# A change to a kernel

A Trainium2 kernel in raw Bass. Each change is traced through the code before it is run; then its result is given, and at the end why.

## The inputs

The reference program's inputs, by name, type and shape:

~~~text
x: float32 [4, 1024, 256]
ctx_1024: float32 [4, 77, 256]
mask_Bx1xSxS2_ff0: float32 [4, 1, 1024, 77]
L0_xattn_ln1_g: float32 [256]
L0_xattn_ln1_b: float32 [256]
L0_xattn_ln2_g: float32 [256]
L0_xattn_ln2_b: float32 [256]
L0_xattn_ln3_g: float32 [256]
L0_xattn_ln3_b: float32 [256]
L0_xattn_a1_wq: float32 [256, 256]
L0_xattn_a1_wk: float32 [256, 256]
L0_xattn_a1_wv: float32 [256, 256]
L0_xattn_a1_wo: float32 [256, 256]
L0_xattn_a1_bo: float32 [256]
L0_xattn_a2_wq: float32 [256, 256]
L0_xattn_a2_wk: float32 [256, 256]
L0_xattn_a2_wv: float32 [256, 256]
L0_xattn_a2_wo: float32 [256, 256]
L0_xattn_a2_bo: float32 [256]
L0_xattn_ff_w1: float32 [256, 2048]
L0_xattn_ff_b1: float32 [2048]
L0_xattn_ff_w2: float32 [1024, 256]
L0_xattn_ff_b2: float32 [256]
L0_xattn_d_q1: float32 [1]
L0_xattn_d_k1: float32 [1]
L0_xattn_d_v1: float32 [1]
L0_xattn_d_w1: float32 [1]
L0_xattn_d_q2: float32 [1]
L0_xattn_d_k2: float32 [1]
L0_xattn_d_v2: float32 [1]
L0_xattn_d_w2: float32 [1]
L1_xattn_ln1_w: float32 [256]
L1_xattn_ln2_w: float32 [256]
L1_xattn_Wq: float32 [256, 1024]
L1_xattn_Wk: float32 [256, 256]
L1_xattn_Wv: float32 [256, 256]
L1_xattn_Wo: float32 [1024, 256]
L1_xattn_Wgate: float32 [256, 1024]
L1_xattn_Wup: float32 [256, 1024]
L1_xattn_Wdown: float32 [1024, 256]
~~~

## The kernel

This version passes the check below. Parts that the changes do not touch are left out, as marked.

~~~python
from contextlib import ExitStack
import concourse.bass as bass
from concourse import mybir
F32 = mybir.dt.float32
BF16 = mybir.dt.bfloat16
I8 = mybir.dt.int8
I16 = mybir.dt.int16
F16 = mybir.dt.float16
U8 = mybir.dt.uint8
ALU = mybir.AluOpType
ACT = mybir.ActivationFunctionType
AX = mybir.AxisListType
B, S, D, M = 4, 1024, 256, 77
T = B * S
H = 16
DH = 16
HD, KV = 64, 4
P = 128
DC = D // P
CH = 256
NT = CH // P
U = T // CH
PARTS = S // CH
LEAD = PARTS
FF = 1024
FC = FF // P
HP = 80
HALF = 8 * HP
KT = S // P
ROWT = H * NT
AHEAD = 2
LAG = 5
SLOTS = 4
QW = 4 * M
BM = B * M
EXP_TANH_SET = 0
LN_EPS, RMS_EPS = 1e-5, 1e-6
PRE_ITEMS = [("tr", "A", 0.6, 0, None), ("q", "A", 1.9, 1.2, "tr"), ("k", "A", 1.9, 0, "tr"), ("v", "A", 1.9, 0, "tr")]
LOW_ITEMS = (
# ... lines 40 to 43 left out
HIGH_ITEMS = (
# ... lines 45 to 51 left out
BEHIND = {("high", "down"): ("low", "g", 0.1)}
ITEMS = {"pre": PRE_ITEMS, "low": LOW_ITEMS, "high": HIGH_ITEMS}
STARTS = {"pre": 2.0, "low": 2.0 * LAG + 3.5, "high": 0.5}
BANKS = 3
US_PER_HALF = 1.85
PAIR_GAP = 2.0
def item(items, name, n=0):
    return [i for i, x in enumerate(items) if x[0] == name][n]
def places(end):
    lo, hi = 0.1, 4.0
    for _ in range(30):
# ... lines 63 to 65 left out
        def ready(c):
# ... lines 67 to 69 left out
            if after:
                at_best = at[c][max(j for j in range(i) if ITEMS[c][j][0] == after)][1] + gap
            if name == "sc2" and i % 2 == item(LOW_ITEMS, "sc2") % 2 and ITEMS[c][i - 1][0] == "sc2":
                at_best = at[c][i - 1][1] + PAIR_GAP
            if (c, name) in BEHIND:
                other, group, gap = BEHIND[c, name]
                last = max(j for j, x in enumerate(ITEMS[other]) if x[0] == group)
                at_best = max(at_best, at[other][last][1] + gap if len(at[other]) > last else float("inf"))
            return max(at_best, at[c][-1][1] if i else 0.0, free[len(order) % BANKS])
        while any(len(at[c]) < len(ITEMS[c]) for c in ITEMS):
            able = {c: max(t, ready(c)) for c in ITEMS if len(at[c]) < len(ITEMS[c])}
            soon = min(able.values())
            left = lambda c: sum(x[2] for x in ITEMS[c][len(at[c]):])
            c = max((c for c in able if able[c] <= soon + 0.1), key=left)
            i = len(at[c])
            stop = able[c] + ITEMS[c][i][2] / US_PER_HALF * rate
# ... lines 86 to 91 left out
AT, ORDER = places(2 * ROWT - 1.5)
def banks(chains):
    out, last = {}, {}
    for k, (c, i) in enumerate(ORDER):
        if c in chains:
            out[c, i] = (k % BANKS, last.get(k % BANKS))
            last[k % BANKS] = (c, i)
    return out
def emptied(chain, engine, i):
    return sum(x[1] == engine for x in ITEMS[chain][:i + 1])
class Beside:
    def __init__(self, *parts):
        self.parts = [[float("-inf"), part] for part in parts]
    def until(self, half):
        while self.parts:
            part = min(self.parts, key=lambda x: x[0])
            if part[0] > half:
                break
            part[0] = next(part[1], None)
            if part[0] is None:
                self.parts.remove(part)
    def rest(self):
        self.until(float("inf"))
class Count:
    def __init__(self, sem, per, taken):
        self.sem, self.per, self.taken = sem, per, taken
    def wait(self, eng, u, k):
        eng.wait_ge(self.sem, u * self.per + (self.per + k))
        if eng.engine in (mybir.EngineType.Pool, mybir.EngineType.SP):
            self.plain(eng)
    def plain(self, eng):
        eng.sem_inc(self.taken, 1)
def xattn_pair(nc, a, out):
    ctx = ExitStack()
    with ctx:
        def sb(name, shape, dt):
            return ctx.enter_context(nc.sbuf_tensor(name, shape, dt))
        def pb(name, shape, dt):
            return ctx.enter_context(nc.psum_tensor(name, shape, dt))
        def sem(name):
            return ctx.enter_context(nc.semaphore(name))
        taken = sem("taken")
        counts = []
        def count(name, per):
            counts.append(Count(sem(name), per, taken))
            return counts[-1]
        def dram(name, shape, dt):
            return nc.dram_tensor(name, shape, dt, kind="Internal").ap()
        q_dram = dram("q_dram", (B, H, 32, S), BF16)
        k_dram = dram("k_dram", (B, H, 32, S), BF16)
        v_dram = dram("v_dram", (T, D), F16)
        k2_dram = dram("k2_dram", (B, P, 4 * QW), BF16)
        v2_dram = dram("v2_dram", (B, H * HP, P), BF16)
        k1_dram = dram("k1_dram", (B, P, 2 * KV * 2 * M), F32)
        vw_dram = dram("vw_dram", (B, H * HP, D), F32)
        def weight(name, rows, cols):
            return sb(name + "_sb", [P, rows // P, cols], F32)
        wq, wk, wv, wo = (weight("a1_w" + x, D, D) for x in "qkvo")
        wq2, wo2 = weight("a2_wq", D, D), weight("a2_wo", D, D)
        w1, w2 = weight("ff_w1", D, 2 * FF), weight("ff_w2", FF, D)
        Wq = weight("Wq", D, H * HD)
        Wgate, Wup, Wdown = weight("Wgate", D, FF), weight("Wup", D, FF), weight("Wdown", FF, D)
        ident = sb("ident", [P, P], F32)
        identb = sb("identb", [P, P], BF16)
        cols = sb("cols", [P, 8, DC], F32)
        b1c = sb("b1c", [P, 2 * FC], F32)
        rows = sb("rows", [P, 3, D], F32)
        raw = sb("raw", [P, 8], F32)
        inv = sb("inv", [P, 8], F32)
        der = sb("der", [P, 8], F32)
        DQ1, DK1, DV1, DW1, DQ2, DK2, DV2, DW2 = range(8)
        AL1, OSC1, AL2, OSC2 = range(4)
        minus1 = sb("minus1", [P, 1], F32)
        eps_half = sb("eps_half", [P, B], F32)
        QM = sb("QM", [P, 4, CH], BF16)
        KC = sb("KC", [P, 4, S], BF16)
        VB = sb("VB", [P, KT, D], F16)
        negmax = sb("negmax", [P, ROWT], F32)
        ebias = sb("ebias", [P, ROWT], F32)
        rowsum = sb("rowsum", [P, ROWT], F32)
        rowden = sb("rowden", [P, ROWT], F32)
        rowinv = sb("rowinv", [P, ROWT], F32)
        E = sb("E", [P, 2, S], F32)
        Pn = sb("Pn", [P, 2, S], I16)
        PT = sb("PT", [P, SLOTS, KT, CH], I16)
        OS = sb("OS", [P, CH], F32)
        oT = sb("oT", [P, DC, CH], F32)
        xa = sb("xa", [P, NT, D], F32)
        haT = sb("haT", [P, DC, CH], F32)
        sta = sb("sta", [P, NT, 6], F32)
        mva = sb("mva", [P, NT, 2], F32)
        rsa = sb("rsa", [P, NT], F32)
        q8 = sb("q8", [P, 2, 2 * CH], I8)
        qkb = sb("qkb", [P, 2, 2, CH], BF16)
        vh = sb("vh", [P, NT, D], F16)
        xs = sb("xs", [P, 2, NT, D], F32)
        xns = sb("xns", [P, 2, NT, D], F32)
        hTs = sb("hTs", [P, 2, DC, CH], F32)
        hids = sb("hids", [P, 2, FC, CH], F32)
        pps = sb("pps", [P, 2, NT, HALF], F32)
        pTs = sb("pTs", [P, 2, 5, CH], F32)
        scs = sb("scs", [P, 2, 3, 8, M], F32)
        st = sb("st", [P, B, 6], F32)
        mv = sb("mv", [P, B, 2], F32)
        va = sb("va", [P, B], F32)
        rs = sb("rs", [P, B], F32)
        nmx = sb("nmx", [P, 2, 3, 8], F32)
        lsum = sb("lsum", [P, 2, 3, 8], F32)
        rsum = sb("rsum", [P, 2, 3, 8], F32)
        o2T = sb("o2T", [P, DC, CH], F32)
        q28 = sb("q28", [P, 2, CH], I8)
# ... lines 203 to 210 left out
        VW = sb("VW", [P, 10, D], F32)
# ... lines 212 to 219 left out
        qc, qs = hid1[:, 0:4, :], hid1[:, 4:8, :]
        rowps = [pb(f"rowps{i}", [P, S], F32) for i in range(2)]
        outps = pb("outps", [P, CH * 2], F32)
        work = [pb(f"work{i}", [P, 2 * CH], F32) for i in range(BANKS)]
# ... lines 224 to 231 left out
        VWS = 4
# ... lines 233 to 249 left out
        v1T = z32[0:HD, 0:KV * BM].rearrange("p (g n) -> p g n", g=KV)
        weights_in = sem("weights_in")
        zeroed = sem("zeroed")
        scratch_zero = sem("scratch_zero")
        setup_dve = sem("setup_dve")
        setup_link = sem("setup_link")
        setup_emptied = sem("setup_emptied")
        setup_pool = sem("setup_pool")
        setup_act = sem("setup_act")
        setup_filled = sem("setup_filled")
        setup_ready = sem("setup_ready")
        setup_placed = sem("setup_placed")
        vw_stored = [sem(f"vw{i}_stored") for i in range(VWS)]
        basics_in = sem("basics_in")
        small_in = sem("small_in")
        context_in = sem("context_in")
        context_zero = sem("context_zero")
        basics_ready = sem("basics_ready")
        pads = sem("pads")
        xa_in = count("xa_in", 16)
        a_bn = count("a_bn", 1)
        a_stats = count("a_stats", 1)
        a_rstd = count("a_rstd", 3)
        a_normed = count("a_normed", 1)
        a_filled = count("a_filled", len(PRE_ITEMS))
        a_emptied = count("a_emptied", len(PRE_ITEMS))
        a_bf16 = count("a_bf16", 3)
        qk_out = count("qk_out", 64)
        v_out = count("v_out", 16)
        k_in = [count(f"k{i}_in", 16) for i in range(4)]
        q_in = [count(f"q{i}_in", 64) for i in range(4)]
        v_in = [count(f"vb{i}_in", 16) for i in range(4)]
        row_filled = count("row_filled", ROWT)
        row_max = count("row_max", ROWT)
        row_bias = count("row_bias", ROWT)
        row_exp = count("row_exp", ROWT)
        row_den = count("row_den", ROWT)
        row_inv = count("row_inv", ROWT)
        row_round = count("row_round", ROWT)
        turned_in = [count(f"turned{i}_in", 16 * H) for i in range(2)]
        probs_used = count("probs_used", H)
        o_ready = count("o_ready", 4)
        o_out = [count(f"o{i}_out", 64) for i in range(4)]
        x_in = count("x_in", 16)
        low_tables = count("low_tables", 32)
        l_filled = count("l_filled", len(LOW_ITEMS))
        l_act = count("l_act", emptied("low", "A", 999))
        l_dve = count("l_dve", emptied("low", "D", 999))
        l_stats = count("l_stats", 2)
        l_rstd = count("l_rstd", 4)
        l_normed = count("l_normed", 2)
        l_biased = count("l_biased", 3)
        q2_ready = count("q2_ready", 1)
        LOW_LINKS = 14
        l_link = count("l_link", LOW_LINKS)
        l_diff = count("l_diff", 4)
        l_exp = count("l_exp", 4)
        rounded = count("rounded", 4)
        l_probs = count("l_probs", 4)
        gelu_ready = count("gelu_ready", 2)
        rope_in = count("rope_in", 32)
        k1_in = count("table1_in", 16)
        mask_in = count("mask_in", 16)
        vw_in = count("vw_in", 32)
        h_filled = count("h_filled", len(HIGH_ITEMS))
        h_act = count("h_act", emptied("high", "A", 999))
        h_dve = count("h_dve", emptied("high", "D", 999))
# ... lines 317 to 319 left out
        HIGH_LINKS = 6
# ... lines 321 to 333 left out
        BASIC_LOADS = 3 + 1
        SMALL_LOADS = 8 + 8
        CONTEXT_LOADS = 4 + 5
        OTHER_LOADS = 9 + 3 + 1
        BASIC_ZEROS = 8
        VW_ITEMS = B * H // 2
        SETUP_ITEMS = 18 + VW_ITEMS
        setup_at = lambda n: 4 + n
        def later(part):
            for half in part:
                yield half + setup_at(SETUP_ITEMS) + 2
        STEP = {"pre": False, "attn": False, "old": False, "low": False, "high": False, "more": False, "setup": False}
        def all_steps(eng, step, before_attention=lambda: None, before_last=lambda: None):
            def loop(first, last, **parts):
                parts = {**STEP, **parts}
                if last - first == 1:
                    step(first, parts)
                    return
                with eng.Fori(0, last - first) as i:
                    step(i + first, parts)
            loop(-LEAD, 0, pre=True)
            before_attention()
            loop(0, 1, pre=True, attn=True, more=True, setup=True)
            loop(1, 2, pre=True, attn=True, more=True, old=True, low=True)
            loop(2, U - LEAD, pre=True, attn=True, more=True, old=True, low=True, high=True)
            before_last()
            loop(U - LEAD, U - 1, attn=True, more=True, old=True, low=True, high=True)
            loop(U - 1, U, attn=True, old=True, low=True, high=True)
            loop(U, U + 1, old=True, low=True, high=True)
            loop(U + 1, U + 2, high=True)
        def side(parts, eng, v, pre=None, low=None, high=None, setup=None):
            runs = [c for c in ITEMS if parts[c]]
            if parts["setup"]:
                return Beside(setup(), later(pre(eng, v + LEAD, runs)))
            return Beside(*[f(eng, v + d, runs) for c, d, f in (("pre", LEAD, pre), ("low", -1, low), ("high", -2, high))
                            if parts[c] and f])
        def tiles(parts, n):
            return parts["old"] if n < 0 else parts["attn"] if n < ROWT else parts["attn"] and parts["more"]
        def pre_load(sp, unit, u):
            a_normed.wait(sp, u, 0)
            a_filled.wait(sp, u, 1 - len(PRE_ITEMS))
            sp.dma_start(xa[:], a["x"].rearrange("b s n -> (b s) n")[tok(unit * CH, CH), :]
                         .rearrange("(t p) n -> p t n", p=P)).then_inc(xa_in.sem, 16)
# ... lines 377 to 389 left out
        def queries(sp, v, h):
            unit = v if h < H else v + 1
            row_filled.wait(sp, v, NT * (h - 3))
            h = h % H
            sp.dma_start(QM[32 * (h % 4):32 * (h % 4) + 32, h % 4, :],
                         q_dram[bass.ds(unit // PARTS, 1), h:h + 1, :, bass.ds(unit % PARTS * CH, CH)]
                         .rearrange("b h r n -> (b h) r n")).then_inc(q_in[h % 4].sem, 16)
        def keys(sp, unit, quad):
            sp.dma_start(KC[:, quad, :], k_dram[bass.ds(unit // PARTS, 1), 4 * quad:4 * quad + 4]
                         .rearrange("b h r n -> (b h) r n")).then_inc(k_in[quad].sem, 16)
        def values_in(sp, unit, quad):
            sp.dma_start(VB[:, :, quad * 4 * DH:(quad + 1) * 4 * DH],
                         v_dram[tok(unit // PARTS * S, S), quad * 4 * DH:(quad + 1) * 4 * DH]
                         .rearrange("(t p) n -> p t n", p=P)).then_inc(v_in[quad].sem, 16)
        def attn_sync(sp, v, parts, beside):
            def output(quad):
                o_ready.wait(sp, v, quad + 1)
                if quad == 0:
                    l_filled.wait(sp, v - 1, 1)
                for j in range(4):
                    h = (4 * quad + j) % H
                    sp.dma_start(oT[DH * (h % 8):DH * (h % 8) + DH, h // 8, :], OS[32 * j:32 * j + DH, :]
                                 ).then_inc(o_out[j].sem, 16)
            def turn(n):
                g, e = n // 2, n % 2
                row_round.wait(sp, v, n + 1)
                if e == 0:
                    probs_used.wait(sp, v, g - SLOTS + 1)
                sp.dma_start_transpose(PT[:, g % SLOTS, :, e * P:(e + 1) * P].bitcast(BF16), Pn[:, e, :].bitcast(BF16)
                                       ).then_inc(turned_in[e].sem, 16)
# ... lines 420 to 479 left out
        def _(sp):
            for c in counts:
                sp.sem_inc(c.sem, c.per)
            def load(loads, arrived):
                for dst, src in loads:
                    sp.dma_start(dst, src, allow_slow_non_contiguous=dst.shape[-1] <= 2 * FC and src.ndim == 2
                                 ).then_inc(arrived, 16)
# ... lines 487 to 550 left out
            def step(v, parts):
                beside = side(parts, sp, v, pre_sync, low_sync, high_sync, setup_sync)
                if parts["attn"] or parts["old"]:
                    attn_sync(sp, v, parts, beside)
                beside.rest()
            def before_attention():
                sp.wait_ge(scratch_zero, 16 * BASIC_ZEROS)
                qk_out.wait(sp, LEAD - 1, qk_out.per)
                v_out.wait(sp, LEAD - 1, v_out.per)
                for h in range(3):
                    queries(sp, 0, h)
                for quad in range(4):
                    keys(sp, 0, quad)
                for quad in range(3):
                    values_in(sp, 0, quad)
            load(context_loads, context_in)
            all_steps(sp, step, before_attention)
            xa_in.wait(sp, U, 16)
            y_out.wait(sp, U - 1, 16)
        def pre_pool(pool, u, runs):
            yield 1.5
            a_stats.wait(pool, u, 1)
            nc.gpsimd.tensor_scalar(rsa[:], mva[:, :, 1], LN_EPS, 1.0, ALU.add, ALU.mult).then_inc(a_rstd.sem, 1)
            a_rstd.wait(pool, u, 1)
            nc.gpsimd.tensor_tensor(rsa[:], rsa[:], eps_half[:, 0:NT], ALU.pow).then_inc(a_rstd.sem, 2)
            for i, dst in ((1, qkb[:, 0].rearrange("p m n -> p (m n)")), (2, qkb[:, 1].rearrange("p m n -> p (m n)")),
                           (3, vh[:].rearrange("p t n -> p (t n)"))):
                yield AT["pre"][i][2] + 0.6
                if i == 1:
                    qk_out.wait(pool, u, 0)
                    v_out.wait(pool, u, 0)
                a_emptied.wait(pool, u, 1 + i)
                nc.gpsimd.tensor_copy(dst, q8[:, i % 2, :]).then_inc(a_bf16.sem, 1)
        def attn_pool(pool, v, parts, beside):
            def bias(n):
                row_max.wait(pool, v, n + 1)
                n = n % ROWT
                nc.gpsimd.tensor_tensor(ebias[:, n:n + 1], negmax[:, n:n + 1], der[:, AL1:AL1 + 1], ALU.mult
                                        ).then_inc(row_bias.sem, 1)
            def inverse(n):
                row_exp.wait(pool, v, n + 1)
                nc.gpsimd.tensor_tensor(rowden[:, n:n + 1], rowsum[:, n:n + 1], raw[:, DW1:DW1 + 1], ALU.mult
                                        ).then_inc(row_den.sem, 1)
                row_den.wait(pool, v, n + 1)
                nc.gpsimd.tensor_tensor(rowinv[:, n:n + 1], rowden[:, n:n + 1], minus1[:], ALU.pow
                                        ).then_inc(row_inv.sem, 1)
            if not parts["old"]:
                for n in range(AHEAD):
                    bias(n)
            for n in range(ROWT):
                if parts["attn"]:
                    inverse(n)
                beside.until(2 * n)
                if tiles(parts, n + AHEAD):
                    bias(n + AHEAD)
                beside.until(2 * n + 1)
        def norm_scale(pool, u, layer, mv, va, rs, stats, rstd, n, rms):
            stats.wait(pool, u, n + 1)
            step = (4 if rms else 2) * n
            if rms:
                nc.gpsimd.tensor_tensor(va, mv[:, :, 0], mv[:, :, 0], ALU.mult).then_inc(rstd.sem, 1)
                rstd.wait(pool, u, step + 1)
                nc.gpsimd.tensor_tensor(va, va, mv[:, :, 1], ALU.add).then_inc(rstd.sem, 1)
                rstd.wait(pool, u, step + 2)
                nc.gpsimd.tensor_scalar(va, va, RMS_EPS, 1.0, ALU.add, ALU.mult).then_inc(rstd.sem, 1)
                rstd.wait(pool, u, step + 3)
            else:
                nc.gpsimd.tensor_scalar(va, mv[:, :, 1], LN_EPS, 1.0, ALU.add, ALU.mult).then_inc(rstd.sem, 1)
                rstd.wait(pool, u, step + 1)
            nc.gpsimd.tensor_tensor(rs, va, eps_half[:, 0:NT], ALU.pow).then_inc(rstd.sem, 1)
        def low_pool(pool, u, runs):
            at = lambda name, n=0: AT["low"][item(LOW_ITEMS, name, n)][2]
            def add_bias(i):
                nc.gpsimd.tensor_tensor(x0, x0, rows[:, i:i + 1, :].broadcast_to([P, NT, D]), ALU.add
                                        ).then_inc(l_biased.sem, 1)
            yield AT["low"][0][0] - 1.5
            x_in.wait(pool, u, 16)
            add_bias(0)
            yield at("wo") + 0.6
            norm_scale(pool, u, 0, mv[:, 0:NT], va[:, 0:NT], rs[:, 0:NT], l_stats, l_rstd, 0, False)
            yield at("wo") + 2.6
            l_normed.wait(pool, u, 1)
            add_bias(1)
            yield at("q2") + 0.3
            l_act.wait(pool, u, emptied("low", "A", item(LOW_ITEMS, "q2")))
            nc.gpsimd.tensor_copy(q2T[:], q28[:]).then_inc(q2_ready.sem, 1)
            for n in range(4):
                t, half = n // 2, n % 2
                yield (at("sc2", 2 * n + 5) if n < 2 else at("sc2", 7) + 2 * n - 2) + 0.6
                rounded.wait(pool, u, n + 1)
                nc.gpsimd.tensor_copy(
                    ppb[:, t, HALF * half:HALF * half + HALF].rearrange("p (h k) -> p h k", k=HP)[:, :, 0:M], p8[:, n % 2]
                ).then_inc(l_probs.sem, 1)
# ... lines 644 to 648 left out
        def high_pool(pool, u, runs):
            at = lambda name, n=0: AT["high"][item(HIGH_ITEMS, name, n)][2]
            half_mv, half_va, half_rs = mv[:, NT:2 * NT], va[:, NT:2 * NT], rs[:, NT:2 * NT]
            def less_max(n):
                max_ready.wait(pool, u, n + 1)
                nc.gpsimd.tensor_tensor(sc1[:, n % 3], sc1[:, n % 3],
                                        nmx[:, 1, n % 3, :].unsqueeze(2).broadcast_to([P, 8, M]),
                                        ALU.add).then_inc(h_diff.sem, 1)
            def probs(n):
                hf, t = n // 2, n % 2
                recip_ready.wait(pool, u, n + 1)
                if n == 2:
                    h_filled.wait(pool, u, item(HIGH_ITEMS, "pt0", 2) + 1)
                nc.gpsimd.tensor_tensor(pp1[:, t, :].rearrange("p (h k) -> p h k", k=HP)[:, :, 0:M], sc1[:, n % 3],
                                        rsum[:, 1, n % 3, :].unsqueeze(2).broadcast_to([P, 8, M]),
                                        ALU.mult).then_inc(h_probs.sem, 1)
            yield at("ffo") + 0.6
            norm_scale(pool, u, 1, half_mv, half_va, half_rs, h_stats, h_rstd, 0, True)
            for hf in range(2):
                for t in range(2):
# ... lines 669 to 673 left out
            yield at("pv1") + 0.6
            norm_scale(pool, u, 1, half_mv, half_va, half_rs, h_stats, h_rstd, 1, True)
            for i in range(4):
                yield at("up", i) + 0.5
                h_dve.wait(pool, u, emptied("high", "D", item(HIGH_ITEMS, "up", i)))
                h = hid1[:, 2 * i:2 * i + 2, :].rearrange("p c n -> p (c n)")
                nc.gpsimd.tensor_tensor(h, hid0[:, 2 * i:2 * i + 2, :].rearrange("p c n -> p (c n)"), h, ALU.mult
                                        ).then_inc(silu_ready.sem, 1)
        @block.gpsimd
        def _(pool):
            nc.gpsimd.memset(pps[:], 0.0).then_inc(zeroed, 1)
            nc.gpsimd.memset(eps_half[:], -0.5).then_inc(setup_pool, 1)
            nc.gpsimd.memset(minus1[:], -1.0).then_inc(setup_pool, 1)
            nc.gpsimd.memset(q8[:], 0).then_inc(setup_pool, 1)
            pool.wait_ge(basics_ready, 1)
            def setup_pool_part():
                yield 1
                pool.wait_ge(setup_dve, 2)
                nc.gpsimd.tensor_scalar(va[0:M, :], mv[0:M, :, 1], RMS_EPS, 1.0, ALU.add, ALU.mult).then_inc(setup_pool, 1)
                pool.wait_ge(setup_pool, 4)
                nc.gpsimd.tensor_tensor(rs[0:M, :], va[0:M, :], eps_half[0:M, :], ALU.pow).then_inc(setup_pool, 1)
            def step(v, parts):
                beside = side(parts, pool, v, pre_pool, low_pool, high_pool, setup_pool_part)
                if parts["attn"] or parts["old"]:
                    attn_pool(pool, v, parts, beside)
                beside.rest()
                if parts["setup"]:
                    pool.wait_ge(weights_in, 16 * OTHER_LOADS)
                    pool.wait_ge(setup_emptied, SETUP_ITEMS)
                    nc.gpsimd.memset(ppb.rearrange("p t (h k) -> p (t h) k", k=HP)[:, :, M:HP], 0.0).then_inc(pads, 1)
                    nc.gpsimd.memset(pp1.rearrange("p t (h k) -> p (t h) k", k=HP)[:, :, M:HP], 0.0).then_inc(pads, 1)
                    pool.wait_ge(pads, 2)
            all_steps(pool, step)
        def exp_table(act):
            act.add_instruction(mybir.InstLoadActFuncSet(act_func_set_id=EXP_TANH_SET, name=nc.get_next_instruction_name(),
                                                         engine=act.engine))
        def scaled(ps, dst, gain, bias):
            for c in range(DC):
                if bias is None:
                    ins = nc.scalar.activation(dst[:, c, :], ps[:, c * CH:(c + 1) * CH], ACT.Copy, scale=cols[:, gain, c:c + 1])
                else:
                    ins = nc.scalar.activation(dst[:, c, :], ps[:, c * CH:(c + 1) * CH], ACT.Identity,
                                               bias=cols[:, bias, c:c + 1], scale=cols[:, gain, c:c + 1])
            return ins
        def pre_act(act, u, runs):
            place = banks(runs)
            for i, (name, *_) in enumerate(PRE_ITEMS):
# ... lines 721 to 726 left out
                step = {"q": DQ1, "k": DK1, "v": DV1}[name]
                a_bf16.wait(act, u, max(i - 2, 0))
                nc.scalar.activation(q8[:, i % 2, :], ps[:], ACT.Copy,
                                     scale=inv[:, step:step + 1]).then_inc(a_emptied.sem, 1)
        def attn_act(act, v, parts, beside):
            def exponent(n):
                row_bias.wait(act, v, n + 1)
                row_round.wait(act, v, n - 1)
                nc.scalar.activation(E[:, n % 2, :], rowps[n % 2][:], ACT.Exp, bias=ebias[:, n:n + 1],
                                     scale=der[:, AL1:AL1 + 1], accum_out=rowsum[:, n:n + 1]).then_inc(row_exp.sem, 1)
            def output(quad):
                probs_used.wait(act, v, 4 * (quad + 1))
                for j in range(4):
                    o_out[j].wait(act, v, 16 * quad)
                nc.scalar.activation(OS[:], outps[:, 0:CH], ACT.Copy, scale=der[:, OSC1:OSC1 + 1]).then_inc(o_ready.sem, 1)
            for n in range(ROWT):
                if parts["attn"]:
# ... lines 744 to 749 left out
        def low_act(act, u, runs):
# ... lines 751 to 753 left out
            def bank(name, n=0):
                i = k(name, n)
                l_filled.wait(act, u, i + 1)
                return work[place["low", i][0]]
# ... lines 758 to 762 left out
            for n in range(4):
                yield at("sc2", 2 * n + 1) + 1
                l_diff.wait(act, u, n + 1)
                nc.scalar.activation(sc0[:, n % 3], sc0[:, n % 3], ACT.Exp, scale=der[:, AL2:AL2 + 1]).then_inc(l_exp.sem, 1)
            for c in range(0, 5, 2):
                yield at("pt2", c)
                nc.scalar.copy(pTb[:, 2 * c:2 * c + 2, :].rearrange("p c n -> p (c n)"),
                               bank("pt2", c)[:, 0:CH].bitcast(BF16)).then_inc(l_act.sem, 1)
            yield at("o2")
            nc.scalar.activation(o2T[:].rearrange("p c n -> p (c n)"), bank("o2")[:], ACT.Copy, scale=der[:, OSC2:OSC2 + 1]
                                 ).then_inc(l_act.sem, 1)
            yield at("tr1")
            scaled(bank("tr1"), hT0, 4, 5).then_inc(l_act.sem, 1)
            for i in range(4):
# ... lines 777 to 781 left out
                for e in range(2):
                    m = 2 * i + e
                    ins = nc.scalar.activation(hid0[:, m, :], ps[:, e * CH:(e + 1) * CH], ACT.Identity,
                                               bias=b1c[:, FC + m:FC + m + 1])
                ins.then_inc(l_act.sem, 1)
            l_act.wait(act, u, emptied("low", "A", k("g", 3)))
# ... lines 788 to 790 left out
        def high_act(act, u, runs):
# ... lines 792 to 794 left out
            def bank(name, n=0):
                i = k(name, n)
                h_filled.wait(act, u, i + 1)
                return work[place["high", i][0]]
            yield at("tr2")
            scaled(bank("tr2"), hT1, 6, None).then_inc(h_act.sem, 1)
            for hf in range(2):
                for t in range(2):
# ... lines 803 to 810 left out
            yield at("tr3")
            scaled(bank("tr3"), hT1, 7, None).then_inc(h_act.sem, 1)
            for i in range(4):
                yield at("gate", i)
# ... lines 815 to 819 left out
        def _(act):
# ... lines 821 to 825 left out
            for dst, src in small:
                act.dma_start(dst, src, allow_slow_non_contiguous=True).then_inc(small_in, 16)
            act.wait_ge(small_in, 16 * SMALL_LOADS)
            act.wait_ge(basics_in, 16 * BASIC_LOADS)
            nc.scalar.activation(identb[:], ident[:], ACT.Copy).then_inc(setup_act, 1)
            act.wait_ge(basics_ready, 1)
            exp_table(act)
            def step(v, parts):
                beside = side(parts, act, v, pre_act, low_act, high_act, lambda: iter(()))
                if parts["attn"] or parts["old"]:
                    attn_act(act, v, parts, beside)
                beside.rest()
                if parts["setup"]:
                    act.wait_ge(weights_in, 16 * OTHER_LOADS)
            all_steps(act, step)
        def pre_dve(dve, u, runs):
            yield 1
            xa_in.wait(dve, u, 16)
            for t in range(NT):
                ins = nc.vector.bn_stats(sta[:, t, :], xa[:, t, :])
            ins.then_inc(a_bn.sem, 1)
            a_bn.wait(dve, u, 1)
            a_bn.plain(dve)
            for t in range(NT):
                ins = nc.vector.bn_aggr(mva[:, t, :], sta[:, t, :])
            ins.then_inc(a_stats.sem, 1)
            yield 2
            a_rstd.wait(dve, u, 3)
            a_stats.wait(dve, u, 1)
            for t in range(NT):
                ins = nc.vector.tensor_scalar(xa[:, t, :], xa[:, t, :], mva[:, t, 0:1], rsa[:, t:t + 1],
                                              ALU.subtract, ALU.mult)
            ins.then_inc(a_normed.sem, 1)
        def attn_dve(dve, v, parts, beside):
            def biggest(n):
                row_filled.wait(dve, v, n + 1)
                n = n % ROWT
                nc.vector.tensor_reduce(negmax[:, n:n + 1], rowps[n % 2][:], AX.X, ALU.max, negate=True
                                        ).then_inc(row_max.sem, 1)
            def rounded_probs(n):
                row_inv.wait(dve, v, n + 1)
                turned_in[n % 2].wait(dve, v, 16 * (n // 2))
                n = n % ROWT
                nc.vector.tensor_scalar(Pn[:, n % 2, :], E[:, n % 2, :], rowinv[:, n:n + 1], 255.0, ALU.mult, ALU.min
                                        ).then_inc(row_round.sem, 1)
            if not parts["old"]:
                for n in range(AHEAD):
                    biggest(n)
            for n in range(ROWT):
                if tiles(parts, n - 1):
                    rounded_probs(n - 1)
                beside.until(2 * n)
                if tiles(parts, n + AHEAD):
                    biggest(n + AHEAD)
                beside.until(2 * n + 1)
        def norm(dve, u, x, xn, at, rms, layer, stats, rstd, normed, n, link):
            for t in range(NT):
                ins = nc.vector.bn_stats(st[:, NT * layer + t, :], x[:, t, :])
            link(ins)
            stats.plain(dve)
            for t in range(NT):
                ins = nc.vector.bn_aggr(mv[:, NT * layer + t, :], st[:, NT * layer + t, :])
            ins.then_inc(stats.sem, 1)
            yield at + 2
            rstd.wait(dve, u, (4 if rms else 2) * (n + 1))
            stats.wait(dve, u, n + 1)
            for t in range(NT):
                r = rs[:, NT * layer + t:NT * layer + t + 1]
                if rms:
                    ins = nc.vector.tensor_scalar(xn[:, t, :], x[:, t, :], r, None, ALU.mult)
                else:
                    ins = nc.vector.tensor_scalar(xn[:, t, :], x[:, t, :], mv[:, NT * layer + t, 0:1], r,
                                                  ALU.subtract, ALU.mult)
            ins.then_inc(normed.sem, 1)
        def low_dve(dve, u, runs):
# ... lines 901 to 903 left out
            links = [0]
            def link(ins):
                links[0] += 1
                ins.then_inc(l_link.sem, 1)
                l_link.wait(dve, u, links[0])
            def bank(name, n=0):
                i = k(name, n)
                l_filled.wait(dve, u, i + 1)
                return work[place["low", i][0]]
            def residual(name):
                ps = bank(name)[:].rearrange("p (t n) -> p t n", t=NT)
                nc.vector.tensor_tensor(x0, ps, x0, ALU.add).then_inc(l_dve.sem, 1)
                l_dve.wait(dve, u, emptied("low", "D", k(name)))
            def softmax_quantised(n):
                l_exp.wait(dve, u, n + 1)
                link(nc.vector.tensor_reduce(lsum[:, 0, n % 3, :], sc0[:, n % 3], AX.X, ALU.add))
                link(nc.vector.reciprocal(rsum[:, 0, n % 3, :], lsum[:, 0, n % 3, :]))
                l_probs.wait(dve, u, max(n - 1, 0))
                nc.vector.scalar_tensor_tensor(out=p8[:, n % 2], in0=sc0[:, n % 3], scalar=inv[:, DW2:DW2 + 1],
                                               in1=rsum[:, 0, n % 3, :].unsqueeze(2).broadcast_to([P, 8, M]),
                                               op0=ALU.mult, op1=ALU.mult).then_inc(rounded.sem, 1)
            yield at("wo")
            l_biased.wait(dve, u, 1)
            residual("wo")
            yield from norm(dve, u, x0, xn0, at("wo"), False, 0, l_stats, l_rstd, l_normed, 0, link)
            for n in range(6):
                if n < 4:
                    for q in range(2):
                        yield at("sc2", 2 * n + q)
                        ps = bank("sc2", 2 * n + q)[:, 0:QW].rearrange("p (h k) -> p h k", h=4)
                        ins = nc.vector.tensor_reduce(nmx[:, 0, n % 3, 4 * q:4 * q + 4], ps, AX.X, ALU.max, negate=True)
                    if n >= 3:
                        rounded.wait(dve, u, n - 2)
                    link(ins)
                    for q in range(2):
                        ps = work[place["low", k("sc2", 2 * n + q)][0]][:, 0:QW].rearrange("p (h k) -> p h k", h=4)
# ... lines 940 to 967 left out
        def high_dve(dve, u, runs):
# ... lines 969 to 971 left out
            links = [0]
            def link(ins):
                links[0] += 1
                ins.then_inc(h_link.sem, 1)
                h_link.wait(dve, u, links[0])
            def bank(name, n=0):
                i = k(name, n)
                h_filled.wait(dve, u, i + 1)
                return work[place["high", i][0]]
            def residual(name, dst, x):
                ps = bank(name)[:].rearrange("p (t n) -> p t n", t=NT)
                nc.vector.tensor_tensor(dst, ps, x, ALU.add).then_inc(h_dve.sem, 1)
                h_dve.wait(dve, u, emptied("high", "D", k(name)))
            def turn_queries(hf):
                for i in range(2):
                    yield at(f"wq{hf}", i)
                    ps = bank(f"wq{hf}", i)[:].rearrange("p (m n) -> p m n", m=2)
                    if hf == 0 and i == 0:
                        rope_in.wait(dve, u, 32)
                    for dst, r in ((qc, 0), (qs, 1)):
                        ins = nc.vector.tensor_tensor(dst[:, 2 * i:2 * i + 2, :], ps,
                                                      rope[:, r:r + 1, :].broadcast_to([P, 2, CH]), ALU.mult)
                    ins.then_inc(h_dve.sem, 1)
            def scores(hf):
                for t in range(2):
                    n = 2 * hf + t
                    for q in range(2):
                        yield at(f"sc{hf}", 2 * t + q)
                        ps = bank(f"sc{hf}", 2 * t + q)[:, 0:QW].rearrange("p (h k) -> p h k", h=4)
                        if q == 0:
                            h_probs.wait(dve, u, max(n - 2, 0))
                        if n == 0 and q == 0:
                            mask_in.wait(dve, u, 16)
# ... lines 1005 to 1008 left out
                    h_dve.wait(dve, u, emptied("high", "D", k(f"sc{hf}", 2 * t + 1)))
                    nc.vector.tensor_reduce(nmx[:, 1, n % 3, :], sc1[:, n % 3], AX.X, ALU.max, negate=True
                                            ).then_inc(max_ready.sem, 1)
            def sums(hf):
                for t in range(2):
                    n = 2 * hf + t
                    yield at(f"sc{hf}", 3) + 1.6 + t
                    h_exp.wait(dve, u, n + 1)
                    link(nc.vector.tensor_reduce(lsum[:, 1, n % 3, :], sc1[:, n % 3], AX.X, ALU.add))
                    nc.vector.reciprocal(rsum[:, 1, n % 3, :], lsum[:, 1, n % 3, :]).then_inc(recip_ready.sem, 1)
            def turned(hf):
                yield at(f"pt{hf}", 1)
                nc.vector.tensor_copy(pT1[:, 2:4, :].rearrange("p c n -> p (c n)"), bank(f"pt{hf}", 1)[:]).then_inc(h_dve.sem, 1)
            def beside_each_other(*parts):
                parts = [[next(p), p] for p in parts]
                while parts:
                    part = min(parts, key=lambda x: x[0])
                    yield part[0]
                    part[0] = next(part[1], None)
                    parts = [p for p in parts if p[0] is not None]
            yield at("ffo")
            l_biased.wait(dve, u, 3)
            residual("ffo", x1, x0)
            y_out.wait(dve, u, 0)
            yield from norm(dve, u, x1, xn1, at("ffo"), True, 1, h_stats, h_rstd, h_normed, 0, link)
            yield from turn_queries(0)
            yield from scores(0)
            yield from beside_each_other(sums(0), turn_queries(1))
            yield from turned(0)
            yield from scores(1)
            def product(hf):
                yield at(f"pv{hf}")
                residual(f"pv{hf}", x1, x1)
            yield from beside_each_other(sums(1), product(0))
            yield from turned(1)
            yield from product(1)
            yield from norm(dve, u, x1, xn1, at("pv1"), True, 1, h_stats, h_rstd, h_normed, 1, link)
            for i in range(4):
                yield at("up", i)
                h_act.wait(dve, u, emptied("high", "A", k("gate", i)))
                h = hid0[:, 2 * i:2 * i + 2, :].rearrange("p c n -> p (c n)")
                nc.vector.scalar_tensor_tensor(out=h, in0=h, scalar=1.0, in1=bank("up", i)[:], op0=ALU.add, op1=ALU.mult
                                               ).then_inc(h_dve.sem, 1)
            yield at("down")
            residual("down", xn1, x1)
            assert links[0] == HIGH_LINKS, links[0]
        @block.vector
        def _(dve):
            links = [0]
            def link(ins):
                links[0] += 1
                ins.then_inc(setup_link, 1)
                dve.wait_ge(setup_link, links[0])
            nc.vector.memset(QM[:].rearrange("p h n -> p (h n)").bitcast(F32), 0.0).then_inc(zeroed, 1)
            nc.vector.memset(outps[:], 0.0).then_inc(zeroed, 1)
            dve.wait_ge(basics_in, 16 * BASIC_LOADS)
            dve.wait_ge(small_in, 16 * SMALL_LOADS)
            link(nc.vector.reciprocal(inv[:], raw[:]))
            link(nc.vector.tensor_tensor(der[:, AL1:AL1 + 1], raw[:, DQ1:DQ1 + 1], raw[:, DK1:DK1 + 1], ALU.mult))
            link(nc.vector.tensor_scalar(der[:, AL1:AL1 + 1], der[:, AL1:AL1 + 1], DH ** -0.5, None, ALU.mult))
            link(nc.vector.scalar_tensor_tensor(out=der[:, OSC1:OSC1 + 1], in0=raw[:, DV1:DV1 + 1], scalar=float(2 ** 24),
                                                in1=raw[:, DW1:DW1 + 1], op0=ALU.mult, op1=ALU.mult))
            link(nc.vector.tensor_tensor(der[:, AL2:AL2 + 1], raw[:, DQ2:DQ2 + 1], raw[:, DK2:DK2 + 1], ALU.mult))
            link(nc.vector.tensor_scalar(der[:, AL2:AL2 + 1], der[:, AL2:AL2 + 1], DH ** -0.5, None, ALU.mult))
            link(nc.vector.tensor_tensor(der[:, OSC2:OSC2 + 1], raw[:, DV2:DV2 + 1], raw[:, DW2:DW2 + 1], ALU.mult))
            dve.wait_ge(setup_link, links[0])
            dve.sem_inc(basics_ready, 1)
            def setup_dve_part():
                yield 1
                dve.wait_ge(context_in, 16 * CONTEXT_LOADS)
                dve.wait_ge(scratch_zero, 16 * BASIC_ZEROS)
                for b in range(B):
                    link(nc.vector.bn_stats(st[0:M, b, :], ctxs[:, b, :]))
                    link(nc.vector.bn_aggr(mv[0:M, b, :], st[0:M, b, :]))
                link(nc.vector.tensor_tensor(va[0:M, :], mv[0:M, :, 0], mv[0:M, :, 0], ALU.mult))
                nc.vector.tensor_tensor(mv[0:M, :, 1], va[0:M, :], mv[0:M, :, 1], ALU.add).then_inc(setup_dve, 2)
                yield 2
                dve.wait_ge(setup_pool, 5)
                for b in range(B):
                    ins = nc.vector.tensor_scalar(ctxn[:, b, :], ctxs[:, b, :], rs[0:M, b:b + 1], None, ALU.mult)
                ins.then_inc(setup_dve, 1)
                n = [0]
                due = lambda: setup_at(n[0]) + 1
                def empty(ins):
                    n[0] += 1
                    ins.then_inc(setup_emptied, 1)
                def bank():
                    dve.wait_ge(setup_filled, n[0] + 1)
                    return work[n[0] % 2]
                for c in range(DC):
                    yield due()
                    empty(nc.vector.tensor_copy(ctxT[:, c, :], bank()[:, 0:BM]))
                for c in range(DC):
                    yield due()
                    empty(nc.vector.tensor_scalar(kvT[:, c, :], bank()[:, 0:BM], cols[:, 6, c:c + 1], None, ALU.mult))
                for m in range(2):
                    yield due()
                    empty(nc.vector.tensor_scalar(k28[:, m, :], bank()[:, 0:BM], inv[:, DK2:DK2 + 1], None, ALU.mult))
                dve.wait_ge(setup_emptied, n[0])
                nc.vector.tensor_copy(k2b, k28).then_inc(setup_ready, 1)
                for i in range(2):
                    yield due()
                    empty(nc.vector.tensor_scalar(v28[:, 2 * i:2 * i + 2, :],
                                                  bank()[0:M, :].rearrange("p (b n) -> p b n", b=2), inv[0:M, DV2:DV2 + 1],
                                                  None, ALU.mult))
                dve.wait_ge(setup_emptied, n[0])
                nc.vector.tensor_copy(v2b, v28).then_inc(setup_ready, 1)
# ... lines 1116 to 1118 left out
                for m in range(2):
                    yield due()
                    ps = bank()
                    link(nc.vector.tensor_tensor(krot[:, m, :], k1s[:, m, :], kcos, ALU.mult))
                    link(nc.vector.tensor_tensor(kpr[:, m, :], ps[:, 0:BM], ksin, ALU.mult))
                    empty(nc.vector.tensor_tensor(krot[:, m, :], krot[:, m, :], kpr[:, m, :], ALU.add))
                for m in range(2):
                    yield due()
                    ins = nc.vector.tensor_scalar(kpr[:, m, :], bank()[:, 0:BM], -1.0, None, ALU.mult)
                    empty(ins)
                dve.wait_ge(setup_emptied, n[0])
# ... lines 1130 to 1144 left out
            def step(v, parts):
                beside = side(parts, dve, v, pre_dve, low_dve, high_dve, setup_dve_part)
                if parts["attn"] or parts["old"]:
                    attn_dve(dve, v, parts, beside)
                beside.rest()
                if parts["setup"]:
                    dve.wait_ge(weights_in, 16 * OTHER_LOADS)
            all_steps(dve, step)
        def turn_tiles(ps, src):
            for c in range(DC):
                for t in range(NT):
                    ins = nc.tensor.transpose(ps[:, c * CH + t * P:c * CH + (t + 1) * P], src[:, t, c * P:(c + 1) * P], ident[:])
            return ins
        def project_T(ps, w, m0, src):
            for e in range(2):
                for c in range(DC):
                    ins = nc.tensor.matmul(ps[:, e * CH:(e + 1) * CH], w[:, c, (m0 + e) * P:(m0 + e + 1) * P], src[:, c, :],
                                           start=(c == 0), stop=(c == DC - 1))
            return ins
        def project_rows(ps, src, w, chunks, at, filled_sem, w0=0, whole=False):
            for t in range(NT):
                for c in range(chunks):
                    if c % 4 == 0 and (t or c) and not whole:
                        yield at[0] + (at[1] - at[0]) * (t + c / chunks) / NT
                    ins = nc.tensor.matmul(ps[:, t * D:(t + 1) * D], src[:, c, t * P:(t + 1) * P], w[:, w0 + c, :],
                                           start=(c == 0), stop=(c == chunks - 1))
            ins.then_inc(filled_sem, 1)
# ... lines 1172 to 1199 left out
        def attn_pe(pe, v, parts, beside):
            def values(g):
                h = g % H
                quarter = 32 * (h % 4)
                if h % 4 == 0:
                    v_in[h // 4].wait(pe, v, 16 * (1 + g // H))
                    o_ready.wait(pe, v, g // 4)
                for sm in turned_in:
                    sm.wait(pe, v, 16 * (g + 1))
                for kt in range(KT):
                    ins = nc.tensor.matmul(outps[quarter:quarter + DH, 0:CH], VB[:, kt, h * DH:(h + 1) * DH],
                                           PT[:, h % SLOTS, kt, :].bitcast(F16), start=(kt == 0), stop=(kt == KT - 1))
                ins.then_inc(probs_used.sem, 1)
            def row(n):
                h, t = n // NT, n % NT
                if n % (4 * NT) == 0:
                    k_in[h % H // 4].wait(pe, v, 16 * (1 + n // ROWT))
                if t == 0:
                    q_in[h % 4].wait(pe, v, 16 * (h // 4 + 1))
                row_exp.wait(pe, v, n - 1)
                h = h % H
                for e in range(2):
                    ins = nc.tensor.matmul(rowps[n % 2][:, e * (S // 2):(e + 1) * (S // 2)], QM[:, h % 4, t * P:(t + 1) * P],
                                           KC[:, h // 4, e * (S // 2):(e + 1) * (S // 2)], start=True, stop=True)
                ins.then_inc(row_filled.sem, 1)
# ... lines 1225 to 1234 left out
        def low_pe(pe, u, runs):
# ... lines 1236 to 1238 left out
            for i, (name, *_) in enumerate(LOW_ITEMS):
# ... lines 1240 to 1253 left out
                elif name == "sc2":
# ... lines 1255 to 1258 left out
                    nc.tensor.matmul(ps[:, 0:QW], q2T[:, q // 2, t * P:(t + 1) * P], K2[:, q, :],
                                     start=True, stop=True).then_inc(l_filled.sem, 1)
                elif name == "pt2":
                    if m == 0:
# ... lines 1263 to 1348 left out
                def bank():
                    if n[0] >= 2:
                        pe.wait_ge(setup_emptied, n[0] - 1)
                    return work[n[0] % 2]
                def fill(ins):
                    n[0] += 1
                    ins.then_inc(setup_filled, 1)
                def turn(src, c):
                    ps = bank()
                    for b in range(B):
                        ins = nc.tensor.transpose(ps[:, b * M:(b + 1) * M], src[:, b, c * P:(c + 1) * P], ident[0:M, 0:M])
                    fill(ins)
                def project(w, m, src, width, part=P):
                    ps = bank()
                    for c in range(DC):
                        ins = nc.tensor.matmul(ps[0:part, 0:width], w[:, c, m * part:(m + 1) * part], src[:, c, :],
                                               start=(c == 0), stop=(c == DC - 1))
                    fill(ins)
# ... lines 1367 to 1418 left out
            def step(v, parts):
                beside = side(parts, pe, v, pre_pe, low_pe, high_pe, setup_pe)
                if parts["attn"] or parts["old"]:
                    attn_pe(pe, v, parts, beside)
                beside.rest()
                if parts["setup"]:
                    pe.wait_ge(weights_in, 16 * OTHER_LOADS)
            all_steps(pe, step, before_last=lambda: a_emptied.wait(pe, U, 0))
def constants():
# ... lines 1428 to 1438 left out
    return {"ident": np.eye(P, dtype=np.float32), "rotT": np.ascontiguousarray(rot.T),
            "kcos": np.ascontiguousarray(np.tile(two(cos)[:, :M], (1, B))),
            "ksin": np.ascontiguousarray(np.tile(two(sin)[:, :M], (1, B))), "rcos": two(cos), "rsin": two(sin)}
def kernel(**inputs):
# ... lines 1443 to 1447 left out
    for name, v in {**inputs, **constants()}.items():
        v = np.ascontiguousarray(v)
        arrays[f"in_{name}"] = v
        args[name] = nc.dram_tensor(f"in_{name}", v.shape, mybir.dt.from_np(v.dtype), kind="ExternalInput").ap()
    out = nc.dram_tensor("out", (B, S, D), F32, kind="ExternalOutput").ap()
# ... lines 1453 to 1456 left out
~~~

## The check

Each version is built for the chip and then run in the instruction-level simulator with its race detector on. The run must end, and the outputs must be finite and agree with the reference within bounds. A version can fail by a data race, a semaphore race, a deadlock, NaN or inf, wrong values, a read of memory that it has not written, or a refusal by the build. The simulator fills memory that was never written with NaN and refuses most reads of bytes that still belong to an earlier tile. The race detector takes semaphore waits and drains, with what follows from them, as order. Queue order serves between TensorE's matmuls and transposes, except in the row-tile case below; on another engine it does not order a compute instruction's write after an earlier compute instruction's read, whatever the distance. It also counts as data races, when nothing orders them, two engines on one PSUM bank and 32-partition quadrant, reads included; two matmuls from different row tiles of one tiling mode into one bank and quadrant; and two Pool instructions in which different Q7 cores both read or both write the same 16 partitions, the cores being counted from each operand's start partition. A wait on an engine's compute instruction covers its earlier compute instructions. Most reads of SBUF or PSUM bytes last written under another tensor's name are refused, padding included.

## Change 1, to the kernel above

~~~diff
--- before.py
+++ after.py
@@ -160,13 +160,13 @@
         inv = sb("inv", [P, 8], F32)
         der = sb("der", [P, 8], F32)
         DQ1, DK1, DV1, DW1, DQ2, DK2, DV2, DW2 = range(8)
-        AL1, OSC1, AL2, OSC2 = range(4)
+        AL1, OSC1, AL2, OSC2, NAL1 = range(5)
         minus1 = sb("minus1", [P, 1], F32)
         eps_half = sb("eps_half", [P, B], F32)
         QM = sb("QM", [P, 4, CH], BF16)
         KC = sb("KC", [P, 4, S], BF16)
         VB = sb("VB", [P, KT, D], F16)
-        negmax = sb("negmax", [P, ROWT], F32)
+        scaled_row = sb("scaled_row", [P, S], BF16)
         ebias = sb("ebias", [P, ROWT], F32)
         rowsum = sb("rowsum", [P, ROWT], F32)
         rowden = sb("rowden", [P, ROWT], F32)
@@ -280,7 +280,6 @@
         q_in = [count(f"q{i}_in", 64) for i in range(4)]
         v_in = [count(f"vb{i}_in", 16) for i in range(4)]
         row_filled = count("row_filled", ROWT)
-        row_max = count("row_max", ROWT)
         row_bias = count("row_bias", ROWT)
         row_exp = count("row_exp", ROWT)
         row_den = count("row_den", ROWT)
@@ -582,11 +581,6 @@
                 a_emptied.wait(pool, u, 1 + i)
                 nc.gpsimd.tensor_copy(dst, q8[:, i % 2, :]).then_inc(a_bf16.sem, 1)
         def attn_pool(pool, v, parts, beside):
-            def bias(n):
-                row_max.wait(pool, v, n + 1)
-                n = n % ROWT
-                nc.gpsimd.tensor_tensor(ebias[:, n:n + 1], negmax[:, n:n + 1], der[:, AL1:AL1 + 1], ALU.mult
-                                        ).then_inc(row_bias.sem, 1)
             def inverse(n):
                 row_exp.wait(pool, v, n + 1)
                 nc.gpsimd.tensor_tensor(rowden[:, n:n + 1], rowsum[:, n:n + 1], raw[:, DW1:DW1 + 1], ALU.mult
@@ -594,15 +588,10 @@
                 row_den.wait(pool, v, n + 1)
                 nc.gpsimd.tensor_tensor(rowinv[:, n:n + 1], rowden[:, n:n + 1], minus1[:], ALU.pow
                                         ).then_inc(row_inv.sem, 1)
-            if not parts["old"]:
-                for n in range(AHEAD):
-                    bias(n)
             for n in range(ROWT):
                 if parts["attn"]:
                     inverse(n)
                 beside.until(2 * n)
-                if tiles(parts, n + AHEAD):
-                    bias(n + AHEAD)
                 beside.until(2 * n + 1)
         def norm_scale(pool, u, layer, mv, va, rs, stats, rstd, n, rms):
             stats.wait(pool, u, n + 1)
@@ -860,8 +849,8 @@
             def biggest(n):
                 row_filled.wait(dve, v, n + 1)
                 n = n % ROWT
-                nc.vector.tensor_reduce(negmax[:, n:n + 1], rowps[n % 2][:], AX.X, ALU.max, negate=True
-                                        ).then_inc(row_max.sem, 1)
+                nc.vector.tensor_scalar(scaled_row[:], rowps[n % 2][:], der[:, NAL1:NAL1 + 1], 3.0e38, ALU.mult, ALU.min,
+                                        accum_out=ebias[:, n:n + 1]).then_inc(row_bias.sem, 1)
             def rounded_probs(n):
                 row_inv.wait(dve, v, n + 1)
                 turned_in[n % 2].wait(dve, v, 16 * (n // 2))
@@ -1066,6 +1055,7 @@
             link(nc.vector.reciprocal(inv[:], raw[:]))
             link(nc.vector.tensor_tensor(der[:, AL1:AL1 + 1], raw[:, DQ1:DQ1 + 1], raw[:, DK1:DK1 + 1], ALU.mult))
             link(nc.vector.tensor_scalar(der[:, AL1:AL1 + 1], der[:, AL1:AL1 + 1], DH ** -0.5, None, ALU.mult))
+            link(nc.vector.tensor_scalar(der[:, NAL1:NAL1 + 1], der[:, AL1:AL1 + 1], -1.0, None, ALU.mult))
             link(nc.vector.scalar_tensor_tensor(out=der[:, OSC1:OSC1 + 1], in0=raw[:, DV1:DV1 + 1], scalar=float(2 ** 24),
                                                 in1=raw[:, DW1:DW1 + 1], op0=ALU.mult, op1=ALU.mult))
             link(nc.vector.tensor_tensor(der[:, AL2:AL2 + 1], raw[:, DQ2:DQ2 + 1], raw[:, DK2:DK2 + 1], ALU.mult))
~~~

### Trace

1. The diff, hunk by hunk.
   - The `der` column names gain `NAL1` = 4, and `der` is `[P, 8]`. `negmax` ([P, 32] F32) goes, and `scaled_row` ([P, 1024] BF16, one copy) comes.
   - The semaphore `row_max` goes.
   - Pool's `bias(n)` goes with its `row_max` wait, its read of `negmax` and its increment of `row_bias`.
   - Both groups of calls to `bias` go, the two before the loop and the one in each trip.
   - In `attn_dve`, `biggest(n)` becomes a `tensor_scalar` from `rowps[n % 2]` into `scaled_row`, with `accum_out=ebias[:, n:n + 1]`, incrementing `row_bias`.
   - The VectorE prologue writes `der[:, 4:5]` as `-1.0` times `AL1`.

2. Who writes `der[:, 4]` before its first read? The new `link(...)` follows the link that finishes `AL1`, and `link` waits for the sum so far. `dve.wait_ge(setup_link, links[0])` uses the running count, so the extra link needs no constant changed. The first `biggest` comes on the same engine after those waits, so the Trainium skill's VectorE warning about a stale `[P, 1]` scalar is met. This closes.

3. Are the operands legal? The input is one PSUM tensor, FP32, 1024 elements over two banks. Both outputs are in SBUF: BF16 `scaled_row` and FP32 `ebias`. The scalar column is FP32 in SBUF. VectorE may read one tensor from PSUM, and the narrow output is not in PSUM. No integer tensor is fed to the accumulator. The operands close.

4. Which value lands in `ebias`? The old path gave `(-max) * AL1`. The new one multiplies each score by `-AL1`; its second op is `min`, with 3.0e38. If the accumulator folds with the second op, the result is min(-AL1*s) = -AL1*max(s) for a positive `AL1`. The second op `min` with a large neutral constant matches this reading. The Trainium skill does not say which op folds. Nothing printed contradicts it, so no value fault is established.

5. Are the `row_bias` counts still right? For `v = 0`, `biggest(0)` and `biggest(1)` run first, then trip n issues `biggest(n + 2)` under `tiles(parts, n + AHEAD)`. The removed Pool calls stood under the same conditions. `exponent(0)` waits for `row_bias` n + 1 = 1, which `biggest(0)` gives. In trip 15, `biggest(17)` gives the 18th. In trip 31, `biggest(33)` computes `33 % 32` = 1, the next unit's second tile. Each unit gives 32, as `ROWT` says. One engine increments the semaphore in both versions, so there is no new semaphore race or count gap.

6. Did the removed Pool wait order anything else? Before, the chain was VectorE, Pool, ScalarE. Now `row_bias` comes straight from the instruction that reads `rowps`. ScalarE's `exponent(n)` reads `rowps[n % 2]` only after `row_bias` n + 1, so the VectorE read is over and the two engines do not meet on a bank. TensorE's `row(n)` waits for `row_exp` n - 1, that is tiles through n - 2, which covers VectorE's read of the same buffer. Pool's `inverse(n)` keeps its own `row_exp` wait. This closes.

7. Can `ebias` be overwritten while ScalarE reads it? Column 0 is rewritten by `biggest(32)`. That waits for `row_filled` 33, `row(32)` waited for `row_exp` 31, and that covers `exponent(0)` of the unit. The rewrite is ordered after the read, and also after the first write.

8. Is there a cycle? `biggest(n + 2)` needs `row(n + 2)`, which needs `row_exp` n + 1, so `exponent(n)`, which needs `biggest(n)`, issued two tiles earlier. The removed hop through Pool only shortens the chain. No deadlock.

9. Is there space? The growth is 2048 bytes less 128, so 1920 bytes per partition. Several allocations are in the omitted lines 203 to 210, so the total cannot be formed. The printed buffers are large, so a refusal for space stays possible but is not shown.

10. Who orders the writes to `scaled_row`? Nothing reads it. Every `biggest` writes the same 2048 bytes, where the old version wrote a separate `negmax` column per tile. For `v = 0`, `biggest(0)` waits for `row_filled` 1 and writes, and `biggest(1)` waits for `row_filled` 2 and writes. Does `row_filled` 2 imply that `biggest(0)` ended? `row(1)` waits for `row_exp` n - 1 = 0, which is met at the start, and its other waits are for queries and keys loaded earlier. TensorE can fill both row buffers before VectorE finishes anything. There is no wait on `row_bias` by VectorE. These two writes have no printed semaphore order.

11. A middle pair: `biggest(17)` and `biggest(18)`. Before `biggest(18)` VectorE runs `rounded_probs(15)`, which waits for `row_inv` 16, hence `exponent(15)`, hence `biggest(15)`. `biggest(18)` itself waits for `row_filled` 19. `row(18)` waited for `row_exp` 17, hence `exponent(16)`, hence `biggest(16)`. `biggest(17)` is not covered by this chain. Side parts run by `beside` sometimes wait on a later VectorE increment, for example a `link`, which covers earlier instructions. In the `v = 0` prologue the two calls are adjacent with no side part, so that cover cannot help there.

12. Does queue order serve? The check takes semaphore waits and drains as order and grants queue order only to TensorE instructions. The VectorE page describes a pipeline flush but warns that it is not a data visibility fence. The check names write after read explicitly and does not spell out write after write. By its general sentence the pair from step 10 counts as unordered.

13. Weighing. Counts, bank order and reuse of `ebias` close on printed lines. The earliest fault is the pair `biggest(0)` and `biggest(1)` on the single `scaled_row`, present on every schedule if the detector holds same-engine writes to the stated rule. Space and the fold op remain lesser risks. The forecast is a data race on `scaled_row`.

Verdict before the run: it fails with a data race (chance of passing: 40 in 100).

### Result

The version failed with a data race.

~~~text
RaceCondition: Single-core race (core 0)
WRITE(scaled_row) without proper synchronization with prior op WRITE(scaled_row) which is DVE instruction #35, but this WRITE is only synchronized with DVE instructions through #34.
Prior Instruction I-5660 : DVE TensorScalarPtr wait:S[row_filled]>=33 out=[dt.bfloat16@scaled_row_set:[[1024, 128], [1, 1024]], dt.float32@ebias_set:[[32, 128], [1, 1]]] in=[dt.float32@rowps0_set:[[1024, 128], [1, 1024]], dt.float32@der_set+4:[[8, 128], [1, 1]], 300000000000000000000000000000000000000] op0=AluOpType.mult reverse0=False op1=AluOpType.min reverse1=False apply_transpose=False is_tensor_scalar_addr=False is_scalar_tensor_tensor=False is_tensor_tensor_scan=False negate_second_output=False  update:S[row_bias]++1
Current Instruction I-5662 : DVE TensorScalarPtr wait:S[row_filled]>=34 out=[dt.bfloat16@scaled_row_set:[[1024, 128], [1, 1024]], dt.float32@ebias_set+1:[[32, 128], [1, 1]]] in=[dt.float32@rowps1_set:[[1024, 128], [1, 1024]], dt.float32@der_set+4:[[8, 128], [1, 1]], 300000000000000000000000000000000000000] op0=AluOpType.mult reverse0=False op1=AluOpType.min reverse1=False apply_transpose=False is_tensor_scalar_addr=False is_scalar_tensor_tensor=False is_tensor_tensor_scan=False negate_second_output=False  update:S[row_bias]++1
~~~

## Trying a fix

Step 10 found this. Waits `row_filled` 33 and 34, less the initial 32, are `biggest(0)` and `biggest(1)`: instruction #35 writes `scaled_row`, while its successor is ordered only through #34. `biggest(n)` needs `row_bias` at n; unlike a second copy, that wait takes no space.

~~~diff
--- before.py
+++ after.py
@@ -849,4 +849,5 @@
             def biggest(n):
                 row_filled.wait(dve, v, n + 1)
+                row_bias.wait(dve, v, n)
                 n = n % ROWT
                 nc.vector.tensor_scalar(scaled_row[:], rowps[n % 2][:], der[:, NAL1:NAL1 + 1], 3.0e38, ALU.mult, ALU.min,
~~~

Count n on `row_bias` means that `biggest(n - 1)` has completed, across unit edges too, because the wait precedes `n % ROWT`. `biggest(0)` needs only the initial 32, so no cycle arises, and each new increment follows its wait. No space is added. What remains is the accumulator's fold, which the race hid, and any order in left-out lines that rested on Pool's removed `row_max` wait. Passing is likely. Chance of passing: 77 in 100.

The patched version passed the check.

The run confirms that the added `row_bias` wait ends the race and that the accumulator's fold, which step 4 read as `min`, keeps the outputs within bounds; the patched version was not run on a chip. The patch cures the fault with real order and keeps the change whole.

## Why change 1 failed

The rule that decides the case: queue order on VectorE does not order a write after an earlier write. The check's general sentence implies it, and the message shows it applied. Before the change, consecutive tiles wrote separate columns, `negmax[:, n:n + 1]`, so they never met on the same bytes.

Whichever write lands last changes no output, so on a chip this pair should be harmless (not run).

The trace in hindsight. Step 10 decided it, with the exact pair that the message names. One detail there is false: "its other waits are for queries and keys loaded earlier". For n = 1, `n % (4 * NT) == 0` is 1 % 8 and `t == 0` is 1 == 0, both untrue, so `row(1)` has no other printed wait than `row_exp`. The finding stands all the more. In step 5, "One engine increments the semaphore in both versions" is not exact: SP's `sp.sem_inc(c.sem, c.per)` also raises `row_bias`, once, to its starting value of 32. The counts of that step hold, since `Count.wait` adds `self.per`.

Step 9's space doubt is settled: the failing version was built and run, and the patched version allocates nothing more. Step 4's guess about the folding op fits the patched version, which keeps `ALU.min` with `accum_out` and passes.

To carry over. When an instruction on an engine other than TensorE gains an output that a later instruction of that engine writes again, find the semaphore wait or drain, direct or through other engines, that orders the later write after the earlier one, even if nothing reads those bytes. Test the prologue first, where a wait such as that of `row(1)` on `row_exp` is already met by the starting value.
